# A change to a kernel

A Trainium2 kernel in raw Bass. Each change is traced through the code before it is run; then its result is given, and at the end why.

## The inputs

From the reference program:

~~~python
kernel_name = 'mk_seq_preln_d2_jaxref_r4_a28b4e'
~~~

The reference program's inputs, by name, type and shape:

~~~text
L0_attn_x: float32 [8, 512, 256]
L0_attn_Wqkv: float32 [768, 256]
L0_attn_bqkv: float32 [768]
L0_attn_Wproj: float32 [256, 256]
L0_attn_bproj: float32 [256]
L0_ffn_gate_w: float32 [256, 8]
L0_ffn_w1: float32 [8, 256, 1024]
L0_ffn_b1: float32 [8, 1024]
L0_ffn_w2: float32 [8, 1024, 256]
L0_ffn_b2: float32 [8, 256]
L1_attn_W_Q: float32 [16, 256, 1]
L1_attn_W_K: float32 [16, 256, 1]
L1_attn_W_V: float32 [16, 256, 64]
L1_attn_W_O: float32 [256, 64, 16]
L1_attn_ln1_w: float32 [256]
L1_attn_ln1_b: float32 [256]
L1_attn_ln2_w: float32 [256]
L1_attn_ln2_b: float32 [256]
L1_attn_W1: float32 [256, 1024]
L1_attn_b1: float32 [1024]
L1_attn_W2: float32 [1024, 256]
L1_attn_b2: float32 [256]
L1_ffn_router_w: float32 [256, 64]
L1_ffn_router_b: float32 [64]
L1_ffn_w1: float32 [64, 256, 64]
L1_ffn_b1: float32 [64, 64]
L1_ffn_w2: float32 [64, 64, 256]
L1_ffn_b2: float32 [64, 256]
L1_ffn_sw1: float32 [2, 256, 512]
L1_ffn_sb1: float32 [2, 512]
L1_ffn_sw2: float32 [2, 512, 256]
L1_ffn_sb2: float32 [2, 256]
~~~

## The kernel

This version passes the check below. Parts that the changes do not touch are left out, as marked.

~~~python
from contextlib import ExitStack
import numpy as np
import concourse.bass as bass
from concourse import mybir
F32 = mybir.dt.float32
F32R = mybir.dt.float32r
BF16 = mybir.dt.bfloat16
I32 = mybir.dt.int32
U32 = mybir.dt.uint32
ALU = mybir.AluOpType
ACT = mybir.ActivationFunctionType
AX = mybir.AxisListType
P = 128
B, S, D = 8, 512, 256
# ... lines 15 to 25 left out
        self.sem = ctx.enter_context(nc.semaphore(name))
        self.name, self.per_turn, self.base, self.n = name, per_turn, base, 0
    def tick(self, amount=1):
        self.n += amount
        return amount
    def at(self, count, turn=None):
        return (0 if turn is None else turn * self.per_turn) + (self.base + count)
    def close(self):
        assert self.per_turn in (0, self.n), (self.name, self.n)
def rsqrt_seed(dve, step, turn, guess, var):
    dve.tensor_scalar(guess.bitcast(I32), var.bitcast(I32), 1, None, ALU.logical_shift_right).then_inc(step.sem, step.tick())
    dve.wait_ge(step.sem, step.at(step.n, turn))
    dve.tensor_scalar(guess.bitcast(I32), guess.bitcast(I32), -1.0, float(0x5F3759DF), ALU.mult, ALU.add).then_inc(step.sem,
            step.tick())
    dve.wait_ge(step.sem, step.at(step.n, turn))
def rsqrt_refine(pool, step, turn, guess, half, tmp, three_halves):
    for _ in range(3):
# ... lines 43 to 46 left out
        pool.tensor_tensor(tmp, three_halves, tmp, ALU.subtract).then_inc(step.sem, step.tick())
# ... lines 48 to 50 left out
def attention0_phase(nc, g, t):
    W3 = 3 * D
    with ExitStack() as ctx:
# ... lines 54 to 152 left out
        def stack_tile(engine, n, m, turned, straight, step, done, turn):
# ... lines 154 to 162 left out
            for at in (0, DH0):
                engine.tensor_tensor(q_stack[m][:, n, :, at:at + DH0], straight[:, 0], turned[:, 0],
                                     ALU.add).then_inc(step.sem, step.tick())
            for at in (0, 2 * DH0):
                engine.tensor_tensor(k_stack[m][:, n, :, at:at + DH0], straight[:, 1], turned[:, 1],
                                     ALU.add).then_inc(step.sem, step.tick())
            engine.tensor_tensor(qk[:, n], straight[:, :], turned[:, :], ALU.add).then_inc(step.sem, step.tick())
            engine.wait_ge(step.sem, step.at(step.n, turn))
            engine.tensor_tensor(q_stack[m][:, n, :, 2 * DH0:3 * DH0], qk[:, n, 0], q_stack[m][:, n, :, 0:DH0],
                                 ALU.subtract).then_inc(done.sem, done.tick())
            engine.tensor_tensor(k_stack[m][:, n, :, DH0:2 * DH0], qk[:, n, 1], k_stack[m][:, n, :, 0:DH0],
                                 ALU.subtract).then_inc(done.sem, done.tick())
# ... lines 175 to 199 left out
        def _(pool):
# ... lines 201 to 207 left out
            def add_bias(s):
                pool.wait_ge(xn_ready.sem, xn_ready.at(TB, s))
                for n in range(TB):
                    pool.tensor_tensor(g.x[:, s * TB + n, :], g.x[:, s * TB + n, :], bias_proj[:, :],
                                       ALU.add).then_inc(bias_added.sem, bias_added.tick())
# ... lines 213 to 226 left out
        def _(dve):
# ... lines 228 to 243 left out
            dve.tensor_scalar(var[:, :], mv[:, :, 1], EPS, None, ALU.add).then_inc(stat_step.sem, stat_step.tick())
# ... lines 245 to 257 left out
            dve.tensor_tensor(w_lo[:, :, :], w_raw, w_hi[:, :, :], ALU.subtract).then_inc(w_split.sem, w_split.tick())
            dve.tensor_tensor(wp_lo[:, :, :], wp_raw, wp_hi[:, :, :], ALU.subtract).then_inc(w_split.sem, w_split.tick())
            assert w_split.n == SPLITS
            dve.wait_ge(refined.sem, refined.at(12))
            def norm(s):
                for n in range(TB):
                    dve.tensor_scalar(xn[:, n, :], g.x[:, s * TB + n, :], mv[:, bass.ds(s * TB + n, 1), 0],
                                      rstd[:, bass.ds(s * TB + n, 1)],
                                      ALU.subtract, ALU.mult).then_inc(xn_ready.sem, xn_ready.tick())
            def low_parts(s, k):
                for c in range(KC):
                    dve.wait_ge(xT_hi.sem, xT_hi.at(c + 1, s))
                    dve.tensor_tensor(xnT_lo[:, c, :], ring[k][:, c * S:(c + 1) * S], xnT_hi[:, c, :],
                                      ALU.subtract).then_inc(xT_lo.sem, xT_lo.tick())
            def biased(s, m, n, k):
                dve.wait_ge(qkv_done.sem, qkv_done.at(n + 1, s))
                dve.tensor_tensor(qk[:, n].rearrange("p q h d -> p (q h d)"), ring[k][:, 0:2 * D],
                                  bias_qkv[:, 0:2 * D],
                                  ALU.add).then_inc(qkv_taken.sem, qkv_taken.tick())
                dve.tensor_tensor(v_heads[m][:, n, :, 0:DH0], ring[k][:, 2 * D:W3].rearrange("p (h d) -> p h d", h=H0),
                                  bias_qkv[:, 2 * D:W3].rearrange("p (h d) -> p h d",
                                                                  h=H0), ALU.add).then_inc(qkv_taken.sem, qkv_taken.tick())
# ... lines 280 to 289 left out
            def low_att(s, k):
                for c in range(KC):
                    dve.wait_ge(attT_hi.sem, attT_hi.at(c + 1, s))
                    dve.tensor_tensor(xnT_lo[:, c, :], ring[k][:, c * S:(c + 1) * S], xnT_hi[:, c, :],
                                      ALU.subtract).then_inc(attT_lo.sem, attT_lo.tick())
            def add_proj(s, k):
                dve.wait_ge(bias_added.sem, bias_added.at(TB, s))
                for n in range(TB):
                    dve.wait_ge(proj_done.sem, proj_done.at(n // 2 * 2 + 2, s))
                    dve.tensor_tensor(g.x[:, s * TB + n, :], g.x[:, s * TB + n, :], tokens(k, n), ALU.add).then_inc(proj_added.sem,
                            proj_added.tick())
            def body(s, m, before, more):
                if more:
                    norm(s + 1)
                for what, r in ORDER:
# ... lines 305 to 319 left out
                    if what == "a2":
# ... lines 321 to 325 left out
                        dve.scalar_tensor_tensor(out=at[:, :, :, 1], in0=top[r % 2][:, :, :], scalar=-1.0,
                                                 in1=at[:, :, :,
                                                        0], op0=ALU.mult, op1=ALU.subtract).then_inc(max_ready.sem, max_ready.tick())
# ... lines 329 to 547 left out
def route0_phase(nc, g, t):
    with ExitStack() as ctx:
# ... lines 550 to 616 left out
        def _(dve):
# ... lines 618 to 627 left out
            dve.tensor_scalar(var[:, :], mv[:, :, 1], EPS, None, ALU.add).then_inc(stat_step.sem, stat_step.tick())
# ... lines 629 to 637 left out
            dve.tensor_tensor(gate_lo[:, :, :], gate_raw[:, :, :], gate_hi[:, :, :], ALU.subtract).then_inc(split.sem,
# ... lines 639 to 641 left out
            with dve.Fori(0, B // 2) as i:
                for q in range(2):
                    dve.wait_ge(y_kept.sem, y_kept.at(q - 1, i))
                    for n in range(TB):
                        at = (i * 2 + q) * TB + n
                        dve.tensor_scalar(y_now[q][:, n, :], g.x[:, at, :], mv[:, bass.ds(at, 1), 0], rstd[:, bass.ds(at, 1)],
                                          ALU.subtract, ALU.mult).then_inc(y_ready.sem, y_ready.tick())
                for q in range(2):
                    for c in range(KC):
                        dve.wait_ge(hi_ready.sem, hi_ready.at(q * KC + c + 1, i))
                        dve.tensor_tensor(yT_lo[q][:, c, :], yT_ps[q][:, c * S:(c + 1) * S], yT_hi[q][:, c, :],
                                          ALU.subtract).then_inc(lo_ready.sem, lo_ready.tick())
# ... lines 654 to 661 left out
            for k in range(2):
# ... lines 663 to 667 left out
                dve.scalar_tensor_tensor(out=C[:, :, :], in0=expert_ids[:, :, :], scalar=float(-E0), in1=A[:, :, :],
                                         op0=ALU.add, op1=ALU.mult).then_inc(route_step.sem, route_step.tick())
# ... lines 670 to 672 left out
                dve.tensor_scalar(first[:, :], first[:, :], float(E0), None, ALU.add).then_inc(route_step.sem,
# ... lines 674 to 678 left out
                if k == 0:
                    dve.tensor_scalar(A[:, :, :], pick[0][:, :, :], -2.0 * HUGE, HUGE, ALU.mult,
                                      ALU.add).then_inc(route_step.sem, route_step.tick())
# ... lines 682 to 686 left out
            dve.tensor_tensor(first[:, :], best[1][:, :], best[0][:, :], ALU.subtract).then_inc(exp_step.sem, exp_step.tick())
            dve.wait_ge(exp_step.sem, exp_step.at(exp_step.n))
            dve.tensor_tensor(both[0][:, :, :], pick[0][:, :, :], pick[1][:, :, :], ALU.add).then_inc(route_step.sem,
# ... lines 690 to 692 left out
            while hop < NT:
                dst = both[1 + k % 2]
                dve.tensor_copy(dst[:, 0:hop, :], src[:, 0:hop, :]).then_inc(route_step.sem, route_step.tick())
                dve.tensor_tensor(dst[:, hop:NT, :], src[:, hop:NT, :], src[:, 0:NT - hop, :],
                                  ALU.add).then_inc(route_step.sem, route_step.tick())
# ... lines 698 to 708 left out
            dve.tensor_scalar(slots_i[:, :], count[:, :], float(SLOT_TOKENS - 1), None, ALU.add).then_inc(route_step.sem,
# ... lines 710 to 716 left out
            dve.tensor_tensor_scan(upto[:, :], one8[:, :], slots[:, :], 0.0, ALU.mult, ALU.add).then_inc(route_step.sem,
                    route_step.tick())
            dve.wait_ge(route_step.sem, route_step.at(route_step.n))
            dve.tensor_tensor(base[:, :], upto[:, :], slots[:, :], ALU.subtract).then_inc(route_step.sem, route_step.tick())
# ... lines 721 to 724 left out
            dve.tensor_tensor(rank[:, :, :], rank[:, :, :], base[:, :].unsqueeze(1).broadcast_to([P, NT, E0]),
                              ALU.add).then_inc(route_step.sem, route_step.tick())
            dve.wait_ge(route_step.sem, route_step.at(route_step.n))
            for k in range(2):
# ... lines 729 to 731 left out
                dve.tensor_reduce(row_f[:, :], A[:, :, :], AX.X, ALU.add).then_inc(route_step.sem, route_step.tick())
# ... lines 733 to 739 left out
            dve.tensor_reduce(over[:, :], o[:, :, :], AX.X, ALU.add).then_inc(route_step.sem, route_step.tick())
# ... lines 741 to 746 left out
            dve.tensor_scalar(first[:, :], g.share[1][:, :], 1.0, None, ALU.add).then_inc(route_step.sem, route_step.tick())
# ... lines 748 to 794 left out
def experts0_phase(nc, g, t):
    with ExitStack() as ctx:
# ... lines 797 to 882 left out
        def _(dve):
# ... lines 884 to 890 left out
            for f in halves:
                dve.tensor_tensor(w1_parts[0][1][:, :, f], w1[:, :, f], w1_parts[0][0][:, :, f],
                                  ALU.subtract).then_inc(w1_split.sem, 1)
            dve.wait_ge(x_hi.sem, x_hi.at(0))
            dve.tensor_tensor(flat(xT_lo[:, :, :]), x_ps[:, :], flat(xT_hi[:, :, :]), ALU.subtract).then_inc(x_lo.sem, 1)
            def slot(k, i, more):
                hi, lo = w1_parts[1 - k]
                def hidden(b):
                    cut = slice(PER_BANK * b, PER_BANK * (b + 1))
                    dve.wait_ge(h_hi.sem, h_hi.at(k * BANKS + b + 1, i))
                    dve.tensor_tensor(h_parts[1][:, cut, :], h[:, cut, :], h_parts[0][:, cut, :],
                                      ALU.subtract).then_inc(h_lo.sem, h_lo.tick())
                def low_half(f):
                    dve.tensor_tensor(lo[:, :, f], w1[:, :, f], hi[:, :, f], ALU.subtract).then_inc(w1_split.sem, w1_split.tick())
                dve.wait_ge(w2_hi.sem, w2_hi.at(k, i))
                dve.tensor_tensor(w2_parts[k][1][:, :, :], w2[:, :, :], w2_parts[k][0][:, :, :],
                                  ALU.subtract).then_inc(w2_lo.sem, w2_lo.tick())
                hidden(0)
                hidden(1)
# ... lines 910 to 914 left out
                hidden(2)
                hidden(3)
                if more:
                    dve.wait_ge(x_hi.sem, x_hi.at(k + 1, i))
                    dve.tensor_tensor(flat(xT_lo[:, :, :]), x_ps[:, :], flat(xT_hi[:, :, :]),
                                      ALU.subtract).then_inc(x_lo.sem, x_lo.tick())
# ... lines 921 to 925 left out
                for n in range(ST):
                    dve.tensor_tensor(ys[k][:, n, :], y_ps[n][:, 0:D], b2[k][:, :], ALU.add).then_inc(y_ready.sem,
# ... lines 928 to 1018 left out
def attention1_phase(nc, g, t):
    with ExitStack() as ctx:
# ... lines 1021 to 1036 left out
        KEYS, QUERIES = 2, 3
        keys = [sb(f"keys{k}", [P, 2, S]) for k in range(KEYS)]
# ... lines 1039 to 1056 left out
        hidden = [running_hidden[:, 2 + m, :] for m in range(2)]
        queries = [sb(f"queries{k}", [P, 2, S]) for k in range(QUERIES - 1)] + [running_hidden[:, 0:2, :]]
# ... lines 1059 to 1063 left out
        hidden_parts = sb("hidden_parts", [P, 2, 2, S], F32R)
# ... lines 1065 to 1073 left out
        znF, trF, yF_full, yF_hi, yF_lo = sig("znF", TB), sig("trF", KC), sig("yF_full", KC), sig("yF_hi", KC), sig("yF_lo", KC)
        angles, tanhs, trig_ready = sig("angles", 2), sig("tanhs", 2), sig("trig_ready", 1)
        front_step, den_done, den_taken, rows_ready = sig("front_step", 3), sig("den_done", 1), sig(
                "den_taken", 1), sig("rows_ready", 1)
# ... lines 1078 to 1087 left out
        up_done, hid_ready, hid_hi, hid_lo, down_done = (sig(n_, FC1) for n_ in ("up_done", "hid_ready", "hid_hi", "hid_lo",
# ... lines 1089 to 1093 left out
        gathered, combined = [sig(f"gathered{m}") for m in range(RING)], sig("combined", 2 * TB)
        RAW = [running_hidden[:, 2:4, :].rearrange("p a s -> p (a s)"), weighted[:, :, :, :].rearrange("p a b s -> p (a b s)")] + [
            tile[:, :] for tile in arrived]
        raw = lambda m, c, n: RAW[m][:, 0:c * n].rearrange("p (c n) -> p c n", c=c)
        STAGED = ((0, 16), (1, 32), (1, 32), (2, 32), (2, 32))
        BIG = ((wqk, "wqk", KC, 2 * ROWS), (wv, "wv", KC, HD1), (wo, "wo", HC, D),
               (w1, "w1_1", KC, F1), (w2, "w2_1", FC1, D))
        part_of = lambda m, k: BIG[m][0][k][:, :, :, :].rearrange("p c q r -> p c (q r)") if BIG[m][0] is wqk else BIG[m][0][k][:, :, :]
        CHUNKS, BACK = B * HC, HC + 4
        STAGES = CHUNKS + BACK + 2
        live = lambda s: 0 <= s < B
        @block.sync
        def _(sp):
            for dst, src in (
                (scale1[:, :], t["ln1_w"][:, :]), (shift1[:, :], t["ln1_b"][:, :]),
                (scale2[:, :], t["ln2_w"][:, :]), (shift2[:, :], t["ln2_b"][:, :]),
                (b1[:, :], t["b1_1"][:, :]), (b2_raw[:, :], t["b2_1"].unsqueeze(0)),
                (both[:, :], t["both"][:, :]), (phase[:, :], t["phase"][:, :]),
            ):
# ... lines 1113 to 1122 left out
            def spread_keys(n):
                m, c, k = n // HC % 2, n % HC, n % KEYS
                for e in range(2):
                    row = rows_store[m, 0:2, 2 * c + e, :].unsqueeze(0).broadcast_to([DH1, 2, S])
                    sp.dma_start(keys[k][e * DH1:(e + 1) * DH1, :, :], row).then_inc(keys_landed[k].sem, 16)
            def spread_queries(n):
                m, c, k = n // HC % 2, n % HC, n % QUERIES
                for e in range(2):
                    row = rows_store[m, 2:4, 2 * c + e, :].unsqueeze(0).broadcast_to([DH1, 2, S])
                    sp.dma_start(queries[k][e * DH1:(e + 1) * DH1, :, :], row).then_inc(queries_landed[k].sem, 16)
# ... lines 1133 to 1141 left out
            for n in range(STAGES):
                s, c = n // HC, n % HC
                if n + KEYS < CHUNKS:
                    sp.wait_ge(weighted_ready.sem, weighted_ready.at(2 * (n + 1)))
                    spread_keys(n + KEYS)
                if c == 5 and live(s + 1):
                    store_rows(s + 1, (s + 1) % 2)
# ... lines 1149 to 1155 stand in the diff
        def _(pool):
            def gather(s, tiles):
                for n in tiles:
                    if s >= 4:
                        pool.wait_ge(trB.sem, trB.at(KC, s - 4))
                        pool.wait_ge(x_plus.sem, x_plus.at(TB, s - 4))
# ... lines 1162 to 1169 left out
            def refine_front(s):
                pool.wait_ge(seeded.sem, seeded.at(3, s))
                refined.n = 0
                ours = slice(s * TB, (s + 1) * TB)
                rsqrt_refine(pool, refined, s, inverse[:, :, ours], half[:, :, ours], newton[:, :, ours], three_halves[:, :, 0:TB])
            gather(0, range(TB))
            gather(1, range(2))
            refine_front(0)
            gather(1, range(2, TB))
            gather(2, range(2))
            refine_front(1)
            gather(2, range(2, TB))
            refine_front(2)
            def refine(s):
                pool.wait_ge(seeded2.sem, seeded2.at(3, s))
                refined2.n = 0
                rsqrt_refine(pool, refined2, s, rstd2[:, :], half2[:, :], newton2[:, :], three_halves[:, 0, 0:TB])
            def residual(s):
                for n in range(TB):
                    pool.wait_ge(mixed_ready.sem, mixed_ready.at(n + 1, s))
                    pool.tensor_tensor(g.x[:, s * TB + n, :], g.x[:, s * TB + n, :], mixed[:, n, :],
# ... lines 1191 to 1202 stand in the diff
                        pool.wait_ge(heads_lo.sem, heads_lo.at(done - 1))
                    pool.tensor_tensor(heads[done % 2][:, :], weighted[:, done % 2, 0, :], weighted[:, done % 2, 1, :],
                                       ALU.add).then_inc(heads_ready.sem, heads_ready.tick())
# ... lines 1206 to 1215 stand in the diff
                    gather(s + 3, range(2, TB))
        @block.vector
        def _(dve):
            dve.memset(three_halves[:, :, :], 1.5).then_inc(stat_step.sem)
            dve.memset(ones[:, :], 1.0).then_inc(stat_step.sem)
            dve.memset(floor[:, :], COS_EPS).then_inc(stat_step.sem)
# ... lines 1222 to 1233 left out
            for k in range(2):
                dve.tensor_tensor(b2_rows[QUAD:QUAD + 1, k, :], b2_raw[:, :], b2_rows[0:1, 0, :],
                                  ALU.subtract).then_inc(stat_step.sem)
            dve.wait_ge(stat_step.sem, SET_UP)
            def low_weights(m):
                _, _, c, n = BIG[m]
                dve.wait_ge(piece_hi.sem, piece_hi.at(m + 1))
                dve.tensor_tensor(part_of(m, 1), raw(m, c, n), part_of(m, 0), ALU.subtract).then_inc(split.sem, split.tick())
            def combine(s, tiles):
                first = 2 * tiles[0]
                for k in range(2):
                    for i, n in enumerate(tiles):
                        if k == 0:
                            dve.wait_ge(gathered[n].sem, 32 * (s + 1))
                        else:
                            dve.wait_ge(combined.sem, combined.at(first + i + 1, s))
                        dve.scalar_tensor_tensor(out=g.x[:, s * TB + n, :], in0=got(n, k), scalar=token(g.share[k], s, n),
                                                 in1=g.x[:, s * TB + n, :], op0=ALU.mult, op1=ALU.add).then_inc(combined.sem)
                for i, n in enumerate(tiles):
                    dve.wait_ge(combined.sem, combined.at(first + len(tiles) + i + 1, s))
                    dve.bn_stats(stats[:, s % 2 * TB + n, :], g.x[:, s * TB + n, :]).then_inc(stat_step.sem)
            def spread_of(s):
                ours = slice(s * TB, (s + 1) * TB)
                dve.wait_ge(stat_step.sem, stat_step.at(TB, s))
                dve.tensor_copy(half[:, 0, s * TB:s * TB + 1], stats[:, s % 2 * TB, 0:1]).then_inc(stat_step.sem)
                for n in range(TB):
                    dve.bn_aggr(mv[:, s * TB + n, :], stats[:, s % 2 * TB + n, :]).then_inc(stat_step.sem)
                dve.wait_ge(stat_step.sem, stat_step.at(2 * TB + 1, s))
                dve.tensor_scalar(var[:, 0, ours], mv[:, ours, 1], EPS, None, ALU.add).then_inc(stat_step.sem)
                dve.tensor_scalar(var[:, 1, ours], mv[:, ours, 1], 1.0 + EPS, EPS * EPS, ALU.mult, ALU.add).then_inc(stat_step.sem)
                dve.wait_ge(stat_step.sem, stat_step.at(2 * TB + 3, s))
                seeded.n = 0
                dve.tensor_scalar(half[:, :, ours], var[:, :, ours], 0.5, None, ALU.mult).then_inc(seeded.sem, seeded.tick())
                rsqrt_seed(dve, seeded, s, inverse[:, :, ours], var[:, :, ours])
            def centre_of(s):
                ours = slice(s * TB, (s + 1) * TB)
                dve.wait_ge(refined.sem, refined.at(12, s))
                dve.scalar_tensor_tensor(out=centre[:, ours], in0=mv[:, ours, 0], scalar=-1.0, in1=twice[:, ours], op0=ALU.mult,
                                         op1=ALU.mult).then_inc(centred.sem)
                dve.scalar_tensor_tensor(out=minus[:, ours], in0=mv[:, ours, 0], scalar=-1.0, in1=rstd[:, ours], op0=ALU.mult,
                                         op1=ALU.mult).then_inc(centred.sem)
            token = lambda ap, s, n: ap[:, bass.ds(s * TB + n, 1)]
            def front(s, m, at):
                if at in ("low0", "low1"):
                    c = int(at[3])
                    dve.wait_ge(yF_hi.sem, yF_hi.at(c + 1, s))
                    dve.tensor_tensor(front_T[m][1][:, c, :], yT[:, c, :], front_T[m][0][:, c, :],
                                      ALU.subtract).then_inc(yF_lo.sem, yF_lo.tick())
                if at == "keys":
                    dve.wait_ge(trig_ready.sem, trig_ready.at(1, s))
                    dve.tensor_tensor_scan(run[0:ROWS, :], ones[0:ROWS, :].broadcast_to([ROWS, S]), trig[:, 1, :], 0.0,
                                           ALU.mult, ALU.add).then_inc(front_step.sem)
                    dve.wait_ge(front_step.sem, front_step.at(1, s))
                    dve.tensor_tensor(run[0:ROWS, :], trig[:, 0, :], run[0:ROWS, :], ALU.mult).then_inc(front_step.sem)
                if at == "queries":
                    dve.wait_ge(den_taken.sem, den_taken.at(1, s))
                    dve.reciprocal(den[:, :], den[:, :]).then_inc(front_step.sem)
                    dve.wait_ge(front_step.sem, front_step.at(3, s))
                    dve.tensor_tensor(den[:, :], trig[:, 0, :], den[:, :], ALU.mult).then_inc(rows_ready.sem, rows_ready.tick())
            def back(s, at):
                if at == "mix":
                    back_step.n = seeded2.n = 0
                    dve.wait_ge(wo_done.sem, wo_done.at(HC, s))
                    for n in range(TB):
                        dve.scalar_tensor_tensor(out=mixed[:, n, :], in0=g.x[:, s * TB + n, :], scalar=token(rstd, s, n),
                                                 in1=tile_of(wo_ps, n),
                                                 op0=ALU.mult, op1=ALU.add).then_inc(mixed_ready.sem, mixed_ready.tick())
                    for n in range(TB):
                        dve.wait_ge(mixed_ready.sem, mixed_ready.at(n + 1, s))
                        dve.bn_stats(stats2[:, n, :], mixed[:, n, :]).then_inc(back_step.sem, back_step.tick())
                    dve.wait_ge(back_step.sem, back_step.at(TB, s))
                    dve.tensor_copy(half2[:, 0:1], stats2[:, 0, 0:1]).then_inc(back_step.sem, back_step.tick())
                    for n in range(TB):
                        dve.bn_aggr(mv2[:, n, :], stats2[:, n, :]).then_inc(back_step.sem, back_step.tick())
                    dve.wait_ge(back_step.sem, back_step.at(2 * TB + 1, s))
                    dve.tensor_scalar(var2[:, :], mv2[:, :, 1], EPS, None, ALU.add).then_inc(back_step.sem, back_step.tick())
                    dve.wait_ge(back_step.sem, back_step.at(2 * TB + 2, s))
                    dve.tensor_scalar(half2[:, :], var2[:, :], 0.5, None, ALU.mult).then_inc(seeded2.sem, seeded2.tick())
                    rsqrt_seed(dve, seeded2, s, rstd2[:, :], var2[:, :])
                if at == "norm":
                    dve.wait_ge(refined2.sem, refined2.at(12, s))
                    dve.scalar_tensor_tensor(out=centre2[:, :], in0=mv2[:, :, 0], scalar=-1.0, in1=rstd2[:, :], op0=ALU.mult,
                                             op1=ALU.mult).then_inc(back_step.sem, back_step.tick())
                if at == "low":
                    for c in range(KC):
                        dve.wait_ge(yB_hi.sem, yB_hi.at(c + 1, s))
                        dve.tensor_tensor(back_T[1][:, c, :], yT[:, c, :], back_T[0][:, c, :],
                                          ALU.subtract).then_inc(yB_lo.sem, yB_lo.tick())
                if at == "add":
                    dve.wait_ge(down_done.sem, down_done.at(FC1, s))
                    dve.wait_ge(x_plus.sem, x_plus.at(TB, s))
                    for n in range(TB):
                        dve.scalar_tensor_tensor(out=g.x[:, s * TB + n, :], in0=tile_of(out_ps, n),
                                                 scalar=token(minus, s, n), in1=g.x[:, s * TB + n, :],
                                                 op0=ALU.add, op1=ALU.add).then_inc(added.sem, added.tick())
            def weigh_keys(n, j):
                k, out = n % 2, run_ps if j == 0 else v_ps[n % 2]
                dve.tensor_tensor(out[:, :], v_ps[k][:, :], keys[k][:, j, :],
                                  ALU.mult).then_inc(weighted_ready.sem, weighted_ready.tick())
            def sum_up(n, j):
                row = run_ps if j == 0 else v_ps[n % 2]
                dve.wait_ge(weighted_ready.sem, weighted_ready.at(2 * n + j + 1))
                dve.tensor_tensor_scan(row[:, :], ones[:, :].broadcast_to([P, S]), row[:, :], 0.0, ALU.mult,
                                       ALU.add).then_inc(scanned.sem, scanned.tick())
            def weigh_queries(n, j):
# ... lines 1339 to 1344 left out
                dve.tensor_tensor(weighted[:, k, j, :], row[:, :], queries[n % QUERIES][:, j, :],
                                  ALU.mult).then_inc(turned.sem, turned.tick())
            LEFT, RIGHT = range(0, 2), range(2, TB)
            combine(0, LEFT)
            combine(0, RIGHT)
            spread_of(0)
            low_weights(0)
            combine(1, LEFT)
            centre_of(0)
            combine(1, RIGHT)
            spread_of(1)
            front(0, 0, "low0")
            front(0, 0, "low1")
            low_weights(1)
            centre_of(1)
            combine(2, LEFT)
            front(0, 0, "keys")
            combine(2, RIGHT)
            spread_of(2)
            front(0, 0, "queries")
            low_weights(2)
            centre_of(2)
            for n in range(STAGES):
                s, c, m = n // HC, n % HC, (n // HC + 1) % 2
                if n < CHUNKS:
                    dve.wait_ge(v_done.sem, v_done.at(n + 1))
                    dve.wait_ge(keys_landed[n % KEYS].sem, keys_landed[n % KEYS].at(32 * (n // KEYS + 1)))
                    if n:
                        dve.wait_ge(turned.sem, turned.at(2 * n - 1))
# ... lines 1374 to 1379 stand in the diff
                    weigh_queries(n, 0)
# ... lines 1381 to 1411 stand in the diff
                _, _, c, n = BIG[m]
                act.wait_ge(staged[STAGED[m][0]].sem, STAGED[m][1])
                act.activation(part_of(m, 0), raw(m, c, n), ACT.Copy).then_inc(piece_hi.sem, piece_hi.tick())
            token = lambda ap, s, n: ap[:, bass.ds(s * TB + n, 1)]
            def norm_front(s):
                act.wait_ge(centred.sem, centred.at(1, s))
                if s:
                    act.wait_ge(trF.sem, trF.at(KC, s - 1))
                for n in range(TB):
                    act.activation(zf[:, n, :], g.x[:, s * TB + n, :], ACT.Identity, bias=token(centre, s, n),
                                   scale=token(twice, s, n)).then_inc(znF.sem, znF.tick())
            def norm_back(s):
                act.wait_ge(back_step.sem, back_step.at(2 * TB + 3, s))
                for n in range(TB):
                    act.activation(zn[:, n, :], mixed[:, n, :], ACT.Identity, bias=centre2[:, n:n + 1],
                                   scale=rstd2[:, n:n + 1]).then_inc(znB.sem, znB.tick())
# ... lines 1428 to 1433 left out
            def front(s, m, at):
                if at in ("turn0", "turn1"):
                    channels(s, int(at[4]), h_ps, trF, yF_full, yF_hi, front_T[m], scale1, shift1)
                if at == "angles":
                    for q in range(2):
                        act.wait_ge(angles.sem, angles.at(q + 1, s))
                        act.activation(trig[:, q, :], h_ps[0:ROWS, :], ACT.Tanh).then_inc(tanhs.sem, tanhs.tick())
                    act.wait_ge(tanhs.sem, tanhs.at(2, s))
                    act.activation(trig[:, :, :], trig[:, :, :], ACT.Sin, scale=float(np.pi / 4),
                                   bias=phase[0:ROWS, :]).then_inc(trig_ready.sem, trig_ready.tick())
                if at == "denominator":
                    act.wait_ge(den_done.sem, den_done.at(1, s))
                    act.activation(den[:, :], h_ps[0:ROWS, :], ACT.Identity, bias=floor[0:ROWS, :]).then_inc(den_taken.sem,
                            den_taken.tick())
            def back_channel(s, c):
                channels(s, c, h_ps, trB, yB_full, yB_hi, back_T, scale2, shift2)
            def hidden_chunk(u):
                act.wait_ge(up_done.sem, up_done.at(u + 1))
                if u >= 2:
                    act.wait_ge(hid_lo.sem, hid_lo.at(u - 1))
                act.activation(hidden[u % 2][:, :], h_ps[:, :], ACT.Gelu_apprx_tanh,
                               bias=b1[:, u % FC1:u % FC1 + 1]).then_inc(hid_ready.sem, hid_ready.tick())
                act.wait_ge(hid_ready.sem, hid_ready.at(u + 1))
                if u >= 2:
                    act.wait_ge(down_done.sem, down_done.at(u - 1))
                act.activation(hidden_parts[:, u % 2, 0, :], hidden[u % 2][:, :], ACT.Copy).then_inc(hid_hi.sem, hid_hi.tick())
            high_weights(0)
            norm_front(0)
            act.wait_ge(loaded.sem, loaded.at(8 * 16))
            front(0, 0, "turn0")
            front(0, 0, "turn1")
            high_weights(1)
            front(0, 0, "angles")
# ... lines 1467 to 1488 stand in the diff
                        act.wait_ge(split.sem, split.at(3))
                    if done >= 2:
# ... lines 1491 to 1496 stand in the diff
            TERMS = ((0, 0), (0, 1), (1, 0))
            def product(out, pairs):
                ops = [(l[a], r[b]) for l, r in pairs for a, b in TERMS]
                for m, (l, r) in enumerate(ops):
                    last = pe.matmul(out, l, r, start=(m == 0), stop=(m == len(ops) - 1))
# ... lines 1502 to 1523 left out
            def turn_front(s, c):
                pe.wait_ge(znF.sem, znF.at(TB, s))
                turn_tokens(zf, c).then_inc(trF.sem, trF.tick())
# ... lines 1527 to 1531 left out
            def find_angles(s):
                pe.wait_ge(yF_lo.sem, yF_lo.at(KC, s))
                if s == 0:
                    pe.wait_ge(split.sem, split.at(1))
                for q in range(2):
                    if q:
                        pe.wait_ge(tanhs.sem, tanhs.at(2 * s + 1))
                    product(h_ps[0:ROWS, :], [([w[:, k, q, :] for w in wqk],
                                               [y[:, k, :] for y in front_T[s % 2]]) for k in range(KC)]).then_inc(angles.sem,
                            angles.tick())
            def denominator(s):
                pe.wait_ge(front_step.sem, front_step.at(2, s))
                pe.matmul(h_ps[0:ROWS, :], both[:, :], run[:, :], start=True, stop=True).then_inc(den_done.sem,
                        den_done.tick())
            def up(u):
# ... lines 1547 to 1550 left out
                else:
                    pe.wait_ge(hid_ready.sem, hid_ready.at(u))
# ... lines 1553 to 1555 left out
            def down(u):
# ... lines 1557 to 1560 left out
                pe.wait_ge(hid_lo.sem, hid_lo.at(u + 1))
                tiles_product(out_ps, hidden_parts, w2, u % FC1, FC1, two_rows).then_inc(down_done.sem, down_done.tick())
# ... lines 1563 to 1567 left out
                pe.wait_ge(heads_lo.sem, heads_lo.at(n + 1))
                tiles_product(wo_ps, head_parts, wo, n % HC, HC, nothing).then_inc(wo_done.sem, wo_done.tick())
            turn_front(0, 0)
            pe.wait_ge(yF_full.sem, yF_full.at(1, 0))
            turn_front(0, 1)
            find_angles(0)
# ... lines 1574 to 1614 stand in the diff
                    down(u - 1)
                if 0 <= n - 2 < CHUNKS:
                    weigh(n - 2)
E1, TOPK1, F1E = 64, 8, 64
ROUTED = E1 * F1E // P
SHARED = 2 * 512 // P
CH = ROUTED + SHARED
FAR = -3.0e38
def experts1_phase(nc, g, t, out):
    with ExitStack() as ctx:
# ... lines 1625 to 1676 left out
        STAGES = [stage_buf[:, :], x_res[:, :, :].rearrange("p a b -> p (a b)")]
# ... lines 1678 to 1686 left out
        def stage(k, src):
            return STAGES[k] if len(src.shape) == 2 else STAGES[k].rearrange("p (c d) -> p c d", d=D)
# ... lines 1689 to 1695 left out
        def _(sp):
# ... lines 1697 to 1706 left out
            def load_piece(m):
                src = PIECES[m][2]
                if m >= len(STAGES):
                    sp.wait_ge(w_ready.sem, w_ready.at(AHEAD + m - len(STAGES) + 1))
# ... lines 1711 to 1721 left out
            for m in range(GROUP + len(STAGES)):
# ... lines 1723 to 1728 left out
            def body(i, more, first):
# ... lines 1730 to 1736 left out
                for c in range(ROUTED):
# ... lines 1738 to 1740 left out
                    if first and c % 2 and GROUP + len(STAGES) + c // 2 < len(PIECES):
                        load_piece(GROUP + len(STAGES) + c // 2)
# ... lines 1743 to 1766 left out
        def _(dve):
# ... lines 1768 to 1771 left out
            def split_piece(m):
# ... lines 1773 to 1775 left out
                dve.tensor_copy(piece[0], STAGES[m % 2]).then_inc(w_hi.sem, w_hi.tick())
                dve.wait_ge(w_hi.sem, w_hi.at(w_hi.n))
                dve.tensor_tensor(piece[1], STAGES[m % 2], piece[0], ALU.subtract).then_inc(w_ready.sem, w_ready.tick())
            def prepare(i, at):
# ... lines 1780 to 1786 left out
                if when("seed"):
# ... lines 1788 to 1792 left out
                    dve.tensor_scalar(var[:, :], mv[:, :, 1], EPS, None, ALU.add).then_inc(prep.sem, prep.tick())
# ... lines 1794 to 1797 left out
                if when("norm"):
                    dve.wait_ge(refined.sem, refined.at(12, i))
                    for n in range(TB):
                        dve.tensor_scalar(x_next[:, n, :], x_next[:, n, :], mv[:, n, 0:1], rstd[:, n:n + 1], ALU.subtract,
                                          ALU.mult).then_inc(normed.sem, normed.tick())
                if when("top"):
                    dve.wait_ge(prepared.sem, prepared.at(LOGITS, i))
                    dve.tensor_tensor(logits[:, :, :], pro_ps[:, 0:TB * E1].rearrange("p (n e) -> p n e", n=TB),
                                           router_b[:, :].unsqueeze(1).broadcast_to([P, TB,
                                                   E1]), ALU.add).then_inc(prep.sem, prep.tick())
# ... lines 1808 to 1812 left out
                    dve.tensor_tensor(expd[:, :, :], logits[:, :, :], top8[:, :, 0:1].broadcast_to([P, TB, E1]),
                                      ALU.subtract).then_inc(exp_step.sem, 1)
# ... lines 1815 to 1829 left out
                if when("split"):
                    for k in range(KC):
                        dve.wait_ge(y_hi.sem, y_hi.at(k + 1, i))
                        dve.tensor_tensor(yT[1][:, k, :], yT_next[:, k, :], yT[0][:, k, :], ALU.subtract).then_inc(y_lo.sem,
                                y_lo.tick())
            STEPS = {5: "stats", 6: "seed", 10: "norm", 18: "top", 22: "keep"}
            def body(i, more, first):
                for c in range(CH):
# ... lines 1838 to 1844 left out
                    dve.tensor_tensor(h_parts[c % 2][1][:, :], h[:, c % 2, :], h_parts[c % 2][0][:, :],
                                      ALU.subtract).then_inc(h_lo.sem, h_lo.tick())
# ... lines 1847 to 1853 left out
                for n in range(TB):
                    dve.wait_ge(y_done.sem, y_done.at(n + 1, i))
                    dve.tensor_tensor(x_res[:, n, :], x_res[:, n, :], y_ps[n][:, 0:D], ALU.add).then_inc(added.sem,
# ... lines 1857 to 1865 left out
        def _(act):
# ... lines 1867 to 1884 left out
            STEPS = {12: "turn0", 14: "turn1", 20: "exp", ROUTED - 1: "share"}
# ... lines 1886 to 1910 left out
        def _(pe):
# ... lines 1912 to 1937 left out
            STEPS = {11: "turn0", 13: "turn1", 16: "logits", 26: "share"}
# ... lines 1939 to 1983 left out
        t["x3"] = nc.dram_tensor("x3", [B, P, TB, D], F32, kind="Internal").ap()
# ... lines 1985 to 2000 left out
def layouts(a):
# ... lines 2002 to 2008 left out
    angles = (pos[:, None] / np.float32(10000.0) ** (np.arange(0, DH0, 2,
                                                               dtype=np.float32) / np.float32(DH0))).astype(np.float32)
    rope = np.stack([np.cos(angles), np.sin(angles)], axis=-1).reshape(S, DH0).astype(np.float32)
# ... lines 2012 to 2064 left out
~~~

## The check

Each version is built for the chip and then run in the instruction-level simulator with its race detector on. The run must end, and the outputs must be finite and agree with the reference within bounds. A version can fail by a data race, a semaphore race, a deadlock, NaN or inf, wrong values, a read of memory that it has not written, or a refusal by the build. The simulator fills memory that was never written with NaN and refuses most reads of bytes that still belong to an earlier tile. The race detector takes semaphore waits and drains, with what follows from them, as order. Queue order serves between TensorE's matmuls and transposes, except in the row-tile case below; on another engine it does not order a compute instruction's write after an earlier compute instruction's read, whatever the distance. It also counts as data races, when nothing orders them, two engines on one PSUM bank and 32-partition quadrant, reads included; two matmuls from different row tiles of one tiling mode into one bank and quadrant; and two Pool instructions in which different Q7 cores both read or both write the same 16 partitions, the cores being counted from each operand's start partition. A wait on an engine's compute instruction covers its earlier compute instructions. Most reads of SBUF or PSUM bytes last written under another tensor's name are refused, padding included.

## Change 1, to the kernel above

~~~diff
--- before.py
+++ after.py
@@ -1149,7 +1149,7 @@
                 if n + QUERIES < CHUNKS:
                     sp.wait_ge(turned.sem, turned.at(2 * (n + 1)))
                     spread_queries(n + QUERIES)
-                if c == 5 and live(s - 2):
+                if c == 6 and live(s - 2):
                     store_tokens(s - 2)
             sp.wait_ge(loaded.sem, loaded.at(loaded.n))
         @block.gpsimd
@@ -1191,12 +1191,6 @@
                                        ALU.add).then_inc(x_plus.sem, x_plus.tick())
             for n in range(STAGES):
                 s, c, done, u = n // HC, n % HC, n - 1, n - BACK
-                if 0 <= u < CHUNKS:
-                    pool.wait_ge(hid_hi.sem, hid_hi.at(u + 1))
-                    pool.tensor_tensor(hidden_parts[:, u % 2, 1, :], hidden[u % 2][:, :], hidden_parts[:, u % 2, 0, :],
-                                       ALU.subtract).then_inc(hid_lo.sem, hid_lo.tick())
-                if c == 2 and live(s - 1):
-                    residual(s - 1)
                 if 0 <= done < CHUNKS:
                     pool.wait_ge(turned.sem, turned.at(2 * (done + 1)))
                     if done >= 2:
@@ -1206,10 +1200,16 @@
                     pool.wait_ge(heads_hi.sem, heads_hi.at(done + 1))
                     pool.tensor_tensor(head_parts[:, done % 2, 1, :], heads[done % 2][:, :], head_parts[:, done % 2, 0, :],
                                        ALU.subtract).then_inc(heads_lo.sem, heads_lo.tick())
-                if c == 0 and s >= 1 and live(s + 2):
-                    refine_front(s + 2)
+                if 0 <= u < CHUNKS:
+                    pool.wait_ge(hid_hi.sem, hid_hi.at(u + 1))
+                    pool.tensor_tensor(hidden_parts[:, u % 2, 1, :], hidden[u % 2][:, :], hidden_parts[:, u % 2, 0, :],
+                                       ALU.subtract).then_inc(hid_lo.sem, hid_lo.tick())
                 if c == 1 and live(s - 1):
                     refine(s - 1)
+                if c == 1 and s >= 1 and live(s + 2):
+                    refine_front(s + 2)
+                if c == 2 and live(s - 1):
+                    residual(s - 1)
                 if c == 4 and live(s + 3):
                     gather(s + 3, range(2))
                 if c == 5 and live(s + 3):
@@ -1374,6 +1374,10 @@
                     weigh_keys(n, 0)
                 if 0 < n <= CHUNKS:
                     weigh_queries(n - 1, 1)
+                if c == 4 and live(s - 1):
+                    back(s - 1, "low")
+                if c == 5 and live(s - 2):
+                    back(s - 2, "add")
                 if n < CHUNKS:
                     sum_up(n, 0)
                     weigh_keys(n, 1)
@@ -1381,31 +1385,27 @@
                     sum_up(n, 1)
                 if n in (2, 4):
                     low_weights(3 if n == 2 else 4)
-                if c == 5 and live(s + 3):
-                    combine(s + 3, LEFT)
-                if c == 6 and live(s + 3):
-                    combine(s + 3, RIGHT)
-                if c == 7 and live(s + 3):
-                    spread_of(s + 3)
-                if c == 2 and s >= 1 and live(s + 2):
-                    centre_of(s + 2)
+                if c == 0 and s >= 1 and live(s + 2):
+                    spread_of(s + 2)
                 if c == 1 and live(s + 1):
                     front(s + 1, m, "low0")
                     front(s + 1, m, "low1")
-                if c == 3 and live(s + 1):
-                    front(s + 1, m, "keys")
-                if c == 5 and live(s + 1):
-                    front(s + 1, m, "queries")
                 if c == 1 and live(s - 1):
                     if s >= 2:
                         dve.wait_ge(x_plus.sem, x_plus.at(TB, s - 2))
                     back(s - 1, "mix")
                 if c == 2 and live(s - 1):
                     back(s - 1, "norm")
-                if c == 3 and live(s - 1):
-                    back(s - 1, "low")
-                if c == 4 and live(s - 2):
-                    back(s - 2, "add")
+                if c == 3 and live(s + 1):
+                    front(s + 1, m, "keys")
+                if c == 3 and s >= 1 and live(s + 2):
+                    centre_of(s + 2)
+                if c == 5 and live(s + 1):
+                    front(s + 1, m, "queries")
+                if c == 6 and live(s + 3):
+                    combine(s + 3, LEFT)
+                if c == 7 and live(s + 3):
+                    combine(s + 3, RIGHT)
         @block.scalar
         def _(act):
             def high_weights(m):
@@ -1467,22 +1467,9 @@
             norm_front(1)
             front(0, 0, "denominator")
             high_weights(2)
-            FRONT = {0: "turn0", 1: "turn1", 2: "angles", 4: "denominator"}
+            front(1, 1, "turn0")
             for n in range(STAGES):
                 s, c, done, u = n // HC, n % HC, n - 1, n - BACK
-                if 0 <= u < CHUNKS:
-                    hidden_chunk(u)
-                if c == 3 and live(s - 1):
-                    back_channel(s - 1, 0)
-                    back_channel(s - 1, 1)
-                if c in FRONT and live(s + 1):
-                    front(s + 1, (s + 1) % 2, FRONT[c])
-                if c == 2 and live(s - 1):
-                    norm_back(s - 1)
-                if c == 7 and live(s + 2):
-                    norm_front(s + 2)
-                if n in (1, 3):
-                    high_weights(3 if n == 1 else 4)
                 if 0 <= done < CHUNKS:
                     act.wait_ge(heads_ready.sem, heads_ready.at(done + 1))
                     if done == 0:
@@ -1491,6 +1478,25 @@
                         act.wait_ge(wo_done.sem, wo_done.at(done - 1))
                     act.activation(head_parts[:, done % 2, 0, :], heads[done % 2][:, :], ACT.Copy).then_inc(heads_hi.sem,
                             heads_hi.tick())
+                if 0 <= u < CHUNKS:
+                    hidden_chunk(u)
+                if c == 0 and live(s + 1):
+                    front(s + 1, (s + 1) % 2, "turn1")
+                if c == 2 and live(s + 1):
+                    front(s + 1, (s + 1) % 2, "angles")
+                if c == 2 and live(s - 1):
+                    norm_back(s - 1)
+                if c == 3 and live(s - 1):
+                    back_channel(s - 1, 0)
+                    back_channel(s - 1, 1)
+                if c == 4 and live(s + 1):
+                    front(s + 1, (s + 1) % 2, "denominator")
+                if c == 6 and live(s + 2):
+                    norm_front(s + 2)
+                if c == 7 and live(s + 2):
+                    front(s + 2, s % 2, "turn0")
+                if n in (1, 3):
+                    high_weights(3 if n == 1 else 4)
         @block.tensor
         def _(pe):
             pe.wait_ge(loaded.sem, loaded.at(8 * 16))
@@ -1574,41 +1580,33 @@
             pe.wait_ge(tanhs.sem, tanhs.at(2, 0))
             denominator(0)
             value(0)
+            pe.wait_ge(den_taken.sem, den_taken.at(1, 0))
+            turn_front(1, 0)
             for n in range(STAGES):
                 s, c, u = n // HC, n % HC, n - BACK
                 if n + 1 < CHUNKS:
                     value(n + 1)
+                if c == 0 and live(s + 1):
+                    pe.wait_ge(yF_full.sem, yF_full.at(1, s + 1))
+                if c in (1, 2) and live(s + 1):
+                    pe.wait_ge(yF_full.sem, yF_full.at(2, s + 1))
+                if c in (3, 4) and live(s + 1):
+                    pe.wait_ge(tanhs.sem, tanhs.at(2, s + 1))
+                if c == 5 and live(s + 1):
+                    pe.wait_ge(den_taken.sem, den_taken.at(1, s + 1))
                 if 0 <= u < CHUNKS:
-                    if live(s + 1) and c == 1:
-                        pe.wait_ge(yF_full.sem, yF_full.at(1, s + 1))
-                    if live(s + 1) and c == 2:
-                        pe.wait_ge(yF_full.sem, yF_full.at(2, s + 1))
-                    if live(s + 1) and c == 3:
-                        pe.wait_ge(tanhs.sem, tanhs.at(2, s + 1))
-                    if live(s + 1) and c == 5:
-                        pe.wait_ge(den_taken.sem, den_taken.at(1, s + 1))
                     up(u)
-                if live(s + 1) and c in (0, 1, 2, 4):
-                    if 0 <= u < CHUNKS:
+                    if c in (0, 2, 3, 4, 7):
                         pe.wait_ge(hid_ready.sem, hid_ready.at(u + 1))
-                    if c == 0:
-                        if s == 0:
-                            pe.wait_ge(den_taken.sem, den_taken.at(1, 0))
-                        turn_front(s + 1, 0)
-                    if c == 1:
-                        pe.wait_ge(yF_full.sem, yF_full.at(1, s + 1))
-                        turn_front(s + 1, 1)
-                    if c == 2:
-                        pe.wait_ge(yF_full.sem, yF_full.at(2, s + 1))
-                        find_angles(s + 1)
-                    if c == 4:
-                        pe.wait_ge(tanhs.sem, tanhs.at(2, s + 1))
-                        denominator(s + 1)
-                if live(s - 1) and c == 3:
-                    if live(s + 1):
-                        pe.wait_ge(tanhs.sem, tanhs.at(2, s + 1))
-                    if 0 <= u < CHUNKS:
-                        pe.wait_ge(hid_ready.sem, hid_ready.at(u + 1))
+                if c == 7 and live(s + 2):
+                    turn_front(s + 2, 0)
+                if c == 0 and live(s + 1):
+                    turn_front(s + 1, 1)
+                if c == 2 and live(s + 1):
+                    find_angles(s + 1)
+                if c == 4 and live(s + 1):
+                    denominator(s + 1)
+                if c == 3 and live(s - 1):
                     turn_back(s - 1, 0)
                     turn_back(s - 1, 1)
                 if 0 <= u - 1 < CHUNKS:
~~~

### Trace

1. The hunks, in the diff's order.
 - sync: `store_tokens(s - 2)` moves from c == 5 to c == 6.
 - Pool: the `hidden_parts`/`hid_lo` block and `residual` move behind the heads work. `refine_front(s + 2)` moves from c == 0 to c == 1, behind `refine`.
 - Vector: `back "low"` moves from c == 3 to c == 4 and `back "add"` from c == 4 to c == 5, both ahead of `sum_up(n, 0)`. `spread_of` moves from c == 7 for s+3 to c == 0 for s+2. `centre_of` moves to c == 3. `combine` moves to c == 6 and c == 7.
 - Scalar: the heads copy comes first. "turn0" of item s+2 moves to c == 7, with item 1 in the prologue. "turn1" moves to c == 0 and `norm_front` to c == 6.
 - Tensor: `turn_front(s + 2, 0)` goes to c == 7 and `turn_front(s + 1, 1)` to c == 0. The `yF_full`, `tanhs` and `den_taken` waits are hoisted ahead of `up(u)`. `hid_ready.at(u + 1)` is waited at c in (0, 2, 3, 4, 7).

2. Loop bounds. `CHUNKS = B * HC`, `BACK = HC + 4` and `STAGES = CHUNKS + BACK + 2`, with B = 8. So STAGES = 8·HC + HC + 6 = 9·HC + 6. The c == 7 stages make HC at least 8. With HC = 8, STAGES = 78, and the last n is 77, which is s = 9, c = 5. For any larger HC the last trip is also s = 9, c = 5. STAGES is unchanged by the diff.

3. sync, `if c == 6 and live(s - 2): store_tokens(s - 2)`.
 - First trip: s = 2, n = 22, stores item 0.
 - Middle trip: s = 5, n = 46, stores item 3.
 - At s = 8, n = 70, it stores item 6.
 - Item 7 would need s = 9, c = 6, so n = 78, which `range(STAGES)` does not reach.
 Is item 7 stored elsewhere? The next printed line after the loop is `sp.wait_ge(loaded.sem, loaded.at(loaded.n))`, then `@block.gpsimd`. No call follows the loop. The old c == 5 reached n = 77 exactly. Item 7's store is therefore never issued.

4. What would the missing store leave behind? The body of `store_tokens` is left out. The printed tensor `t["x3"] = nc.dram_tensor("x3", [B, P, TB, D], F32, kind="Internal")` has one block of [P, TB, D] per item, the shape of the tokens of one s. It is Internal, so no input fills it. `experts1_phase` works on `x_next` and `x_res` for each item; its load lines are left out. Block 7 keeps the simulator's NaN fill if this is the buffer.

5. Could the missing store hang something first? Counts on the sync queue are taken with `loaded.n` as the code is built, so an unissued store would also be left out of such a count. Any wait inside `store_tokens` simply goes unissued. A per-turn signal for stores is not visible, and `close()` compares only a set `per_turn` with `n`. No printed wait names a store.

6. Vector "add" at c == 5. For item s-2 the last chunk is u = 8s-9, and `down(u - 1)` runs it at n = 8s+4, c == 4 on the tensor queue. That stage needs only `hid_lo` from Pool's earlier stage and `front_step` 2 from Vector's c == 3. At s = 9, n = 77 the add still runs for item 7. Item 7 is thus computed in `g.x` but not stored. No cycle.

7. Vector "low" at c == 4 ahead of `sum_up(n, 0)`. It waits `yB_hi`, from Scalar's `back_channel` at c == 3, fed by `turn_back` at c == 3. Those wait on `norm_back` (c == 2), which waits `back_step`, then `refined2` from Pool's c == 1. Every source is in an earlier stage. Closed.

8. Front chain for item s+2, s >= 1. `combine(s + 3, ...)` at c == 6 and 7 of the preceding s provides its statistics, and `spread_of` follows at c == 0. Pool `refine_front` at c == 1 waits `seeded`. `centre_of` at c == 3 waits `refined.at(12, s)`. `norm_front` at c == 6 waits `centred`, and `turn_front(s + 2, 0)` at c == 7 waits `znF`. For s = 1 the item is 3, combined at s = 0; items 0 to 2 are done in the prologue. The order is consistent.

9. Pool's stage c == 1 puts `refine` after `hid_lo`. The hidden block waits `hid_hi`, from Scalar, which waits `heads_ready`, already issued by Pool in that stage. `refine` waits `seeded2` from Vector's "mix", which waits `wo_done`. The tensor queue's `weigh(n - 2)` at c == 1 waits `heads_lo.at(n - 1)`, from Pool's preceding stage. No cycle.

10. Is `yT` overwritten by "turn0" at c == 7 before "low" (c == 4) has read it? Scalar's c == 7 first waits `heads_ready`. Pool incremented it after `turned.at(2 * (done + 1))`, that is Vector's `weigh_queries(n - 1, 1)` at c == 7, after "low". A wait covers that engine's earlier instructions, so this closes. In the prologue `den_done` follows `front_step` 2, which comes after low0 and low1.

11. Is `front_T[s % 2]` overwritten at c == 7 while item s still needs it? The last `value` of item s is chunk 8s+7, issued at n = 8s+6. `turn_front(s + 2, 0)` comes later on the tensor queue and its `trF` gates Scalar, if `channels` waits `tr` as its argument suggests; its body is left out. The Trainium skill's TensorE page says matmuls complete in program order.

12. `h_ps` reuse. `turn_front` at c == 7 follows `hid_ready.at(u + 1)`, or at n = 7 the `den_taken` wait of c == 5. c == 0 waits `yF_full` 1, c == 1 and 2 wait `yF_full` 2, c == 3 and 4 wait `tanhs` 2, and c == 5 waits `den_taken`. Each hoisted wait has its source in the preceding Scalar stages. The guard between `turn_back` and the next `up` is in left-out lines of `up` that the diff does not alter.

13. Weighing. The rescheduled chains close. The store of item 7 is missing on every schedule, by the bound of step 2. Its DRAM block stays unwritten and would keep the NaN fill. A label of never-written read is the near alternative, and wrong values a remote one. Since unwritten memory is filled with NaN, the forecast is that NaN turns up in the final phase.

Verdict before the run: it produces NaN or inf (chance of passing: 4 in 100).

### Result

The version produced NaN or inf.

~~~text
NonfiniteError: x3 has 131072 nan elements, 100%
~~~

## Trying a fix

Step 3 found this fault: the store of item 7 is never issued. The message counts 131072 elements, which is P * TB * D = 128 * 4 * 256, one item's block of `x3`, and 100% of it is NaN, the fill of unwritten memory.

~~~diff
--- before.py
+++ after.py
@@ -1150,5 +1150,5 @@
                     sp.wait_ge(turned.sem, turned.at(2 * (n + 1)))
                     spread_queries(n + QUERIES)
-                if c == 6 and live(s - 2):
+                if c == 5 and live(s - 2):
                     store_tokens(s - 2)
             sp.wait_ge(loaded.sem, loaded.at(loaded.n))
~~~

At n = 77, s = 9 and c = 5, so item 7 is stored and all eight blocks are written. Vector's add also stands at c == 5, ahead of `sum_up`, and needs nothing that sync issues after the store, so waiting on `added`, likely in `store_tokens`, closes no cycle. STAGES and the other queues stay as they are. What remains is a fault that the NaN hid, or a race of the moved store, resting on left-out waits. Chance of passing: 86 in 100.

The patched version passed the check.

The pass confirms that the missing store was the fault, and that no second one stood behind it in the simulator; the patched version was not run on a chip. The patch cures the fault. It gives up only the later stage for `store_tokens`; every other moved stage stays, though no run tested those hunks one by one. The wait on `added` inside `store_tokens` is a guess at left-out lines, marked as likely. By the same arithmetic, running one more stage on every queue should issue the store too.

## Why change 1 failed

The rule is loop arithmetic from the code: an item's last action runs only if its stage lies inside `range(STAGES)`. Item s - 2 = 7 needs s = 9, and STAGES = 9·HC + 6 ends that s at c = 5. Before the change the guard `c == 5` met this last trip exactly, with no stage to spare. The NaN fill comes from the check's terms. On a chip the block would hold whatever DRAM held before, so the last item would be wrong there too (not run).

The trace in hindsight. The forecast of the trace was right, by the real cause. Step 3 decided it, and step 4 tied it to `x3` by shape.

Step 6 is false in "That stage needs only `hid_lo` from Pool's earlier stage and `front_step` 2": before `down(u - 1)` the tensor queue at c == 4 also waits `hid_ready.at(u + 1)` while `0 <= u < CHUNKS` holds and, while `live(s + 1)` holds, `tanhs.at(2, s + 1)`. The verdict does not depend on it.

Step 4 inferred the unprinted body of `store_tokens`; steps 11 and 12 leaned on unprinted parts of `channels` and `up`. The patched version's pass settles their doubts for the simulator, since it keeps the changed schedule on Pool, Vector, Scalar and Tensor.

To carry over. When a change moves a per-item action to a later stage of a software-pipelined loop, compute the last trip's s and c from the loop bound and check that the last item's action still falls inside it, the final store above all.
